# A change to a kernel

A Trainium2 kernel in Tile. Each change is traced through the code before it is run; then its result is given, and at the end why.

## The inputs

From the reference program:

~~~python
kernel_name = 'mk_xattn_seq_d4_seqx_r4_3fb1d8'
~~~

The reference program's inputs, by name, type and shape:

~~~text
x: float32 [16, 100, 512]
ctx_2048: float32 [16, 361, 512]
mask_Bx1xSxS2_ff0: float32 [16, 1, 100, 361]
mask_BxS2_bf1: bool [16, 361]
L0_xattn_Wq: float32 [512, 512]
L0_xattn_bq: float32 [512]
L0_xattn_Wk: float32 [512, 128]
L0_xattn_bk: float32 [128]
L0_xattn_Wv: float32 [512, 128]
L0_xattn_bv: float32 [128]
L0_xattn_Wo: float32 [512, 512]
L0_xattn_bo: float32 [512]
L0_xattn_gamma: float32 [512]
L0_xattn_beta: float32 [512]
L1_xattn_ln1_w: float32 [512]
L1_xattn_ln1_b: float32 [512]
L1_xattn_ln2_w: float32 [512]
L1_xattn_ln2_b: float32 [512]
L1_xattn_maa_x: float32 [512]
L1_xattn_maa_w1: float32 [512, 160]
L1_xattn_maa_w2: float32 [5, 32, 512]
L1_xattn_maa_stack: float32 [1, 5, 512]
L1_xattn_time_decay: float32 [512]
L1_xattn_td_w1: float32 [512, 64]
L1_xattn_td_w2: float32 [64, 512]
L1_xattn_u: float32 [32, 16, 1]
L1_xattn_Wr: float32 [512, 512]
L1_xattn_Wk: float32 [512, 512]
L1_xattn_Wv: float32 [512, 512]
L1_xattn_Wg: float32 [512, 512]
L1_xattn_Wo: float32 [512, 512]
L1_xattn_gn_w: float32 [512]
L1_xattn_gn_b: float32 [512]
L1_xattn_ffn_maa_k: float32 [512]
L1_xattn_ffn_maa_r: float32 [512]
L1_xattn_Wfk: float32 [512, 512]
L1_xattn_Wfr: float32 [512, 512]
L1_xattn_Wfv: float32 [512, 512]
L2_xattn_ln1_w: float32 [512]
L2_xattn_ln1_b: float32 [512]
L2_xattn_q_w: float32 [512, 512]
L2_xattn_q_b: float32 [512]
L2_xattn_k_w: float32 [512, 512]
L2_xattn_k_b: float32 [512]
L2_xattn_v_w: float32 [512, 512]
L2_xattn_v_b: float32 [512]
L2_xattn_cproj_w: float32 [512, 512]
L2_xattn_cproj_b: float32 [512]
L2_xattn_ln2_w: float32 [512]
L2_xattn_ln2_b: float32 [512]
L2_xattn_fc_w: float32 [512, 2048]
L2_xattn_fc_b: float32 [2048]
L2_xattn_proj_w: float32 [2048, 512]
L2_xattn_proj_b: float32 [512]
L3_xattn_ln1_w: float32 [512]
L3_xattn_ln1_b: float32 [512]
L3_xattn_ln2_w: float32 [512]
L3_xattn_ln2_b: float32 [512]
L3_xattn_maa_x: float32 [512]
L3_xattn_maa_w1: float32 [512, 160]
L3_xattn_maa_w2: float32 [5, 32, 512]
L3_xattn_maa_stack: float32 [1, 5, 512]
L3_xattn_time_decay: float32 [512]
L3_xattn_td_w1: float32 [512, 64]
L3_xattn_td_w2: float32 [64, 512]
L3_xattn_u: float32 [32, 16, 1]
L3_xattn_Wr: float32 [512, 512]
L3_xattn_Wk: float32 [512, 512]
L3_xattn_Wv: float32 [512, 512]
L3_xattn_Wg: float32 [512, 512]
L3_xattn_Wo: float32 [512, 512]
L3_xattn_gn_w: float32 [512]
L3_xattn_gn_b: float32 [512]
L3_xattn_ffn_maa_k: float32 [512]
L3_xattn_ffn_maa_r: float32 [512]
L3_xattn_Wfk: float32 [512, 512]
L3_xattn_Wfr: float32 [512, 512]
L3_xattn_Wfv: float32 [512, 512]
~~~

## The kernel

This version passes the check below. Parts that the changes do not touch are left out, as marked.

~~~python
from contextlib import ExitStack
from itertools import cycle
import concourse.bass as bass
import concourse.tile as tile
from concourse import mybir
from concourse.masks import make_identity
from concourse._compat import with_exitstack
F32 = mybir.dt.float32
U8 = mybir.dt.uint8
AF = mybir.ActivationFunctionType
ALU = mybir.AluOpType
AX = mybir.AxisListType
B, L, E, S2 = 16, 100, 512, 361
NC = E // 128
G = 4
NG = B // G
T = G * L
FLT_MAX = 3.4028234663852886e38
KW = 121
KEYS = ((0, 121), (240, 121), (121, 119))
# ... lines 21 to 27 left out
def xattn_sequence(ctx: ExitStack, tc: tile.TileContext, d: dict, out: bass.AP):
    nc = tc.nc
    PSUM = bass.MemoryType.PSUM
    const = ctx.enter_context(tc.tile_pool(name="const", bufs=1))
    xpool = ctx.enter_context(tc.tile_pool(name="xres", bufs=1))
    wring = ctx.enter_context(tc.tile_pool(name="wring", bufs=5))
    def psum_bank(es, name, bufs):
        pool = es.enter_context(tc.tile_pool(name=name, bufs=bufs, space=PSUM))
        return lambda n: pool.tile([128, 512], F32, tag="mm", name=n)
    def psum_ring(es, name, n):
        pool = es.enter_context(tc.tile_pool(name=name, bufs=1, space=PSUM))
        turns = cycle([pool.tile([128, 512], F32, name=f"{name}{i}") for i in range(n)])
        return lambda: next(turns)
    def load_w(src, name):
        t = wring.tile([128, NC, 512], F32, tag="w", name=name)
        nc.sync.dma_start(out=t, in_=src.rearrange("(c p) n -> p c n", p=128))
        return t
    def project(ps, lhs, rhs, n=NC):
        for c in range(n):
            nc.tensor.matmul(out=ps, lhsT=lhs(c), rhs=rhs(c), start=(c == 0), stop=(c == n - 1))
    def pin(ins):
        tc.keep_in_program_order(ins)
    def mm(**kw):
        pin(nc.tensor.matmul(**kw))
    def turn(out, in_, ident):
        pin(nc.tensor.transpose(out, in_, ident))
# ... lines 54 to 59 stand in the diff
    nc.gpsimd.memset(mhalf, -0.5)
    heads8 = const.tile([128, 8], F32, name="heads8")
    nc.vector.tensor_reduce(heads8, ident.rearrange("p (h j) -> p h j", j=16), AX.X, ALU.add)
    xb = [xpool.tile([L, E], F32, tag=f"x{b}", name=f"x{b}") for b in range(B)]
    def ln_stats(pool, rows, eps, name):
        n = len(rows)
        mv = pool.tile([L, n, 2], F32, tag="mv", name=f"mv_{name}")
        rstd = pool.tile([L, n], F32, tag="rstd", name=f"rstd_{name}")
        ve = pool.tile([L, n], F32, tag="ve", name=f"ve_{name}")
        for i, row in enumerate(rows):
            st = pool.tile([L, 6], F32, tag="st", name=f"st_{name}_{i}")
            nc.vector.bn_stats(out=st, in_=row)
            nc.vector.bn_aggr(out=mv[:, i, :], in_=st)
        nc.gpsimd.tensor_scalar(ve, mv[:, :, 1], eps, None, ALU.add)
        nc.gpsimd.tensor_tensor(rstd, ve, mhalf[:L, :n], ALU.pow)
        return mv, rstd
    def ln_to_channels(pool, g, w, bb, dst, eps, name, bank):
        rows = [xb[g * G + i] for i in range(G)]
        mv, rstd = ln_stats(pool, rows, eps, name)
        xn = []
        for i in range(G):
            t = pool.tile([L, E], F32, tag="xn", bufs=G + 1, name=f"xn_{name}_{i}")
            nc.vector.tensor_scalar(
                t, rows[i], mv[:, i, 0:1], rstd[:, i : i + 1], ALU.subtract, ALU.mult
            )
            xn.append(t)
        for c in range(NC):
            ps = bank(f"lnT_{name}_{c}")
            for i in range(G):
                nc.tensor.transpose(
                    ps[:, i * L : (i + 1) * L], xn[i][:, c * 128 : (c + 1) * 128], ident[:L, :L]
                )
            nc.scalar.activation(
                dst(c), ps[:, :T].rearrange("p (b t) -> p b t", t=L), AF.Identity,
                bias=bb[:, c : c + 1], scale=w[:, c : c + 1],
            )
    def layer0(next_weights):
        with ExitStack() as es:
            one = es.enter_context(tc.tile_pool(name="l0_one", bufs=1))
            two = es.enter_context(tc.tile_pool(name="l0_two", bufs=2))
            score = psum_ring(es, "l0_sc", 6)
            ps_acc = es.enter_context(tc.tile_pool(name="l0_acc", bufs=1, space=PSUM))
            ps_misc = es.enter_context(tc.tile_pool(name="l0_misc", bufs=1, space=PSUM))
            bank = lambda name: ps_misc.tile([128, 512], F32, tag="m", name=name)
            wk = one.tile([128, NC, 128], F32, name="l0_wk")
            wv = one.tile([128, NC, 128], F32, name="l0_wv")
            vec = one.tile([128, 6], F32, name="l0_vec")
            bq, bk, bv = vec[:, 0:4], vec[:, 4:5], vec[:, 5:6]
            rows = one.tile([L, 3, E], F32, name="l0_rows")
            par01 = one.tile([128, 2], F32, name="l0_par")
            bqs = one.tile([128, 4], F32, name="l0_bqs")
            kb = one.tile([128, 2], F32, name="l0_kb")
            i32 = ident.rearrange("p (r s) -> p s r", s=32)
            msel = one.tile([128, 2, KW], F32, name="l0_msel")
            osel = one.tile([KW, 8, 32], F32, name="l0_osel")
            rsel = one.tile([128, 4, 128], F32, name="l0_rsel")
            vzs = [one.tile([KW, 3, 2, 128], F32, name=f"vz{i}") for i in range(2)]
            nms = [one.tile([L, 4, 128], F32, name=f"nm{i}") for i in range(2)]
            live, qzs, xTs, last = {}, {}, {}, {}
            def load(b):
                ct = two.tile([128, NC, S2], F32, tag="ct", name=f"ct_{b}")
                nc.sync.dma_start(
                    out=ct,
                    in_=d["ctxT"][:, b * S2 : (b + 1) * S2].rearrange("(c p) s -> p c s", p=128),
                )
                mask = two.tile([L, S2], F32, tag="mask", bufs=3, name=f"mask_{b}")
                nc.sync.dma_start(out=mask, in_=d["mask0"][b])
                nc.sync.dma_start(out=xb[b], in_=d["x"][b])
                live[b] = {"ct": ct, "mask": mask}
            def load_x(g):
                xTs[g] = two.tile([128, NC, T], F32, tag="xT", bufs=1, name=f"xT_{g}")
                nc.sync.dma_start(
# ... lines 132 to 176 stand in the diff
                nm, qz = nms[b % 2], qzs[b // G]
                sl = slice(b % G * L, (b % G + 1) * L)
                ss = [score() for r in range(4)]
                for r in BURST:
                    rs = slice(32 * r, 32 * r + 32)
                    mm(
                        out=ss[r][:L, :S2], lhsT=qz[rs, q, sl], rhs=kz[rs, par, :],
                        start=True, stop=True,
                    )
                for r in range(4):
                    junk = two.tile([L, S2], F32, tag="junk", bufs=1, name=f"junk_{b}_{par}_{q}_{r}")
                    col = 32 * r + par
                    nc.vector.tensor_tensor_reduce(
                        out=junk, in0=ss[r][:L, :S2], in1=mask, scale=-1.0, scalar=FLT_MAX,
                        op0=ALU.add, op1=ALU.min, accum_out=nm[:, q, col : col + 1],
                    )
            def turn_maxima(b):
                ps = bank(f"nmT_{b}")
                for q in BURST:
                    turn(ps[:, q * L : (q + 1) * L], nms[b % 2][:, q, :], ident[:L, :L])
                live[b]["nx"] = two.tile([128, T], F32, tag="nx", bufs=1, name=f"nx0_{b}")
                nc.scalar.copy(live[b]["nx"], ps[:, :T])
                live[b]["pt"], live[b]["pa"] = {}, {}
            def weights(b, k):
                par, j = k // 3, k % 3
                t = live[b]
                k0 = KEYS[j][0]
                sl = slice(b % G * L, (b % G + 1) * L)
                pt = t["pt"][k] = two.tile([KW, 4, T], F32, tag="pt", bufs=7, name=f"pt0_{b}_{k}")
                st = [score() for r in range(4)]
                for r in BURST:
                    rs = slice(32 * r, 32 * r + 32)
                    mm(
                        out=st[r][:KW, :T], lhsT=t["kz"][rs, par, k0 : k0 + KW],
                        rhs=qzs[b // G][rs, :, sl], start=True, stop=False,
                    )
                for r in range(4):
                    rs = slice(32 * r, 32 * r + 32)
                    mm(
                        out=st[r][:KW, :T], lhsT=msel[rs, par, :], rhs=t["nx"][rs, :],
                        start=False, stop=True,
                    )
                for r in range(4):
                    nc.vector.tensor_tensor(
                        pt[:, r, :].rearrange("p (q t) -> p q t", t=L),
                        st[r][:KW, :T].rearrange("p (q t) -> p q t", t=L),
                        t["maskT"][:, j, None, :].to_broadcast([KW, 4, L]), ALU.add,
                    )
                nc.scalar.activation(pt, pt, AF.Exp)
                if j == 1:
                    pa = t["pa"][par] = two.tile([KW, 4, T], F32, tag="pa", name=f"pa_{b}_{par}")
                    nc.gpsimd.tensor_tensor(pa, t["pt"][k - 1], pt, ALU.add)
                elif j == 2:
# ... lines 230 to 248 stand in the diff
                            out=live[b]["acc"][rs, T : T + L], lhsT=osel[:, 4 * par + q, :],
# ... lines 250 to 282 stand in the diff
            wq = load_w(d["L0_Wq"], "l0_wq")
            load_x(0)
            nc.sync.dma_start(out=wv, in_=d["L0_Wv"].rearrange("(c p) n -> p c n", p=128))
            load(1)
            wo = load_w(d["L0_Wo"], "l0_wo")
            nc.sync.dma_start(out=rows, in_=d["L0_rows"].partition_broadcast(L))
            h8 = heads8.rearrange("p (r two) -> p two r", two=2)
            nc.vector.tensor_reduce(par01, h8, AX.X, ALU.add)
            nc.vector.tensor_scalar(bqs, bq, 0.25, None, ALU.mult)
            nc.vector.tensor_scalar(kb, par01, bk, None, ALU.mult)
            m2 = one.tile([128, 2], F32, name="l0_m2")
            nc.vector.tensor_reduce(m2, i32[:, 0:2, :], AX.X, ALU.add)
            nc.vector.tensor_copy(msel, m2[:, :, None].to_broadcast([128, 2, KW]))
            for t in nms + vzs + [osel]:
                nc.gpsimd.memset(t, 0.0)
            for i in range(8):
                nc.gpsimd.memset(osel[:, i, i : i + 1], 1.0)
                nc.vector.tensor_copy(
                    rsel[:, i % 4, :].rearrange("p (r h c) -> p h r c", h=2, c=16)[:, i // 4],
# ... lines 302 to 364 stand in the diff
        return {k: t[:, i, :] for i, k in enumerate(RWKV_VECS)}
    def time_mix(n, ws, next_weights):
        with ExitStack() as es:
            one = es.enter_context(tc.tile_pool(name=f"l{n}a_one", bufs=1))
            two = es.enter_context(tc.tile_pool(name=f"l{n}a_two", bufs=2))
            dram = es.enter_context(
                tc.tile_pool(name=f"l{n}a_dram", bufs=2, space=bass.MemoryType.DRAM)
            )
            ps_vb = es.enter_context(tc.tile_pool(name=f"l{n}a_vb", bufs=2, space=PSUM))
            ps_acc = es.enter_context(tc.tile_pool(name=f"l{n}a_acc", bufs=1, space=PSUM))
            mm_tile = psum_bank(es, f"l{n}a_mm", 3)
            vec = rwkv_vecs(one, n)
            w1 = one.tile([128, NC, 160], F32, name="maa_w1")
            nc.sync.dma_start(out=w1, in_=d[f"L{n}_maa_w1"].rearrange("(c p) n -> p c n", p=128))
            w2a = one.tile([128, E], F32, name="maa_w2a")
            nc.sync.dma_start(out=w2a, in_=d[f"L{n}_maa_w2"][0:128, :])
            w2b = one.tile([32, E], F32, name="maa_w2b")
            nc.sync.dma_start(out=w2b, in_=d[f"L{n}_maa_w2"][128:160, :])
            td1 = one.tile([128, NC, 64], F32, name="td_w1")
            nc.sync.dma_start(out=td1, in_=d[f"L{n}_td_w1"].rearrange("(c p) n -> p c n", p=128))
            td2 = one.tile([64, E], F32, name="td_w2")
            nc.sync.dma_start(out=td2, in_=d[f"L{n}_td_w2"])
            st01 = one.tile([128, NC, B, 2], F32, name="st01")
            nc.sync.dma_start(out=st01, in_=d["st01"])
            s0 = two.tile([128, NC, B, 16], F32, tag="xm", name="s0")
# ... lines 390 to 394 left out
            nc.vector.tensor_scalar(gwb[:, 0, :], vec["gn_w"], 0.5, None, ALU.mult)
            nc.vector.tensor_scalar(gwb[:, 1, :], vec["gn_b"], 0.5, None, ALU.mult)
# ... lines 397 to 404 left out
            nc.vector.tensor_scalar(mean, ones, 1.0 / 16, None, ALU.mult)
            fold = one.tile([128, 32], F32, name="fold")
            nc.vector.tensor_reduce(fold, ident.rearrange("p (r s) -> p s r", s=32), AX.X, ALU.add)
# ... lines 408 to 420 left out
            s0r = one.tile([128, 4, NC, 4, B], F32, name="s0r")
            for r in range(4):
                rs = slice(32 * r, 32 * r + 32)
                ps = mm_tile(f"s0_{n}_{r}")
                for c in range(NC):
                    for jq in range(4):
                        mm(
                            out=ps[32 * jq : 32 * jq + 32, c * 64 : (c + 1) * 64], lhsT=ident[rs, rs],
                            rhs=s0[rs, c].rearrange("p b (g q) -> p q g b", q=4)[:, jq],
                            start=True, stop=True,
                        )
                nc.scalar.copy(s0r[:, r].rearrange("p c g b -> p (c g b)"), ps[:, : NC * 64])
# ... lines 433 to 435 left out
            def projections(g):
# ... lines 437 to 445 left out
                rows = [xb[g * G + i] for i in range(G)]
                mv, rstd = ln_stats(two, rows, 1e-5, f"a{nm}")
                xn = []
                for i in range(G):
                    t = two.tile([L, E], F32, tag="xn", bufs=G, name=f"xn_a{nm}_{i}")
                    nc.vector.tensor_scalar(
                        t, rows[i], mv[:, i, 0:1], rstd[:, i : i + 1], ALU.subtract, ALU.mult
                    )
                    xn.append(t)
# ... lines 455 to 458 left out
                for c in range(NC):
                    ps = mm_tile(f"lnT_a{nm}_{c}")
                    for i in range(G):
                        turn(
                            ps[:, i * L : (i + 1) * L], xn[i][:, c * 128 : (c + 1) * 128], ident[:L, :L]
                        )
                    nc.scalar.activation(
                        xa(c), steps(ps[:, :T]), AF.Identity,
                        bias=vec["ln1_b"][:, c : c + 1], scale=vec["ln1_w"][:, c : c + 1],
                    )
                    nc.gpsimd.tensor_tensor(
                        steps(sx[:, c, :]), ext[:, c, :, 0:L], xa(c), ALU.subtract
                    )
                    nc.vector.scalar_tensor_tensor(
                        steps(xm[:, c, :]), steps(sx[:, c, :]), vec["maa_x"][:, c : c + 1], xa(c),
                        ALU.mult, ALU.add,
# ... lines 475 to 478 left out
                for z, lo, hi in ((z0, 0, 128), (z1, 128, 160)):
                    ps = mm_tile(f"z_{nm}_{lo}")
                    project_pinned(ps[: hi - lo, :T], lambda c: w1[:, c, lo:hi], lambda c: xm[:, c, :])
# ... lines 482 to 484 left out
                def mixed(f, c):
# ... lines 486 to 488 left out
                    cols = slice(c * 128, (c + 1) * 128)
                    rs = slice(32 * f, 32 * f + 32)
                    mm(
                        out=ps[:, :T], lhsT=w2a[rs, cols] if f < 4 else w2b[:, cols],
                        rhs=z0[rs, :] if f < 4 else z1, start=True, stop=True,
                    )
                    tm = two.tile([128, T], F32, tag="tm", bufs=3, name=f"tm_{nm}_{f}_{c}")
                    nc.vector.scalar_tensor_tensor(
                        tm, ps[:, :T], vec[f"stack{f}"][:, c : c + 1], sx[:, c, :], ALU.add, ALU.mult
                    )
                    nc.gpsimd.tensor_tensor(steps(xjs[f][:, c, :]), steps(tm), xa(c), ALU.add)
                def linear(f, w, co, name):
                    ps = mm_tile(f"{name}_{nm}_{co}")
                    project_pinned(
# ... lines 503 to 506 left out
                k = two.tile([128, NC, T], F32, tag="k", bufs=1, name=f"k_{nm}")
                v = two.tile([128, NC, T], F32, tag="v", bufs=1, name=f"v_{nm}")
# ... lines 509 to 511 left out
                for co in range(NC):
                    nc.scalar.copy(k[:, co, :], linear(0, ws["Wk"], co, "k"))
# ... lines 514 to 522 left out
                project_pinned(ps[:64, :T], lambda c: td1[:, c, :], lambda c: xjs[1][:, c, :])
# ... lines 524 to 528 left out
                for co in range(NC):
                    ps = mm_tile(f"wd_{nm}_{co}")
                    mm(
# ... lines 532 to 534 left out
                    nc.scalar.activation(
                        ew, ps[:, :T], AF.Exp, bias=vec["time_decay"][:, co : co + 1], scale=1.0
# ... lines 537 to 539 left out
                    nc.scalar.activation(steps(wd)[:, :, 1:L], steps(ew)[:, :, 0 : L - 1], AF.Exp, scale=-1.0)
                    store("w", co, wd)
                    yield 0.7
                for co in range(NC):
                    nc.scalar.copy(v[:, co, :], linear(2, ws["Wv"], co, "v"))
# ... lines 545 to 548 left out
                for co in range(NC):
                    r = stage(f"r_{nm}_{co}")
                    nc.scalar.copy(r, linear(3, ws["Wr"], co, "r"))
# ... lines 552 to 555 left out
                    nc.vector.scalar_tensor_tensor(
                        ruk, r, vec["u"][:, co : co + 1], k[:, co, :], ALU.mult, ALU.mult
# ... lines 558 to 560 left out
                    mm(out=ps[:, :T], lhsT=ones, rhs=ruk, start=True, stop=True)
                    og = stage(f"og_{nm}_{co}")
                    nc.vector.tensor_tensor(og, ps[:, :T], v[:, co, :], ALU.mult)
                    store("o", co, og)
                    yield 0.7
                for co in range(NC):
                    ps = linear(4, ws["Wg"], co, "g")
                    th = two.tile([128, T], F32, tag="tm", bufs=3, name=f"th_{nm}_{co}")
                    nc.scalar.activation(th, ps, AF.Tanh, scale=0.5)
                    g2 = stage(f"g2_{nm}_{co}")
                    nc.vector.scalar_tensor_tensor(g2, th, 1.0, ps, ALU.add, ALU.mult)
                    store("g", co, g2)
                    yield 2.8
            def recurrence(g, after):
# ... lines 575 to 578 left out
                def norm(c):
                    og = ogs[c]
                    nc.vector.tensor_tensor(og, accs[c][:, :T], og, ALU.add)
                    yield
                    ps = mm_tile(f"gm_{nm}_{c}")
                    mm(out=ps[:, :T], lhsT=mean, rhs=og, start=True, stop=True)
                    nc.vector.tensor_tensor(og, og, ps[:, :T], ALU.subtract)
# ... lines 586 to 589 left out
                    mm(out=ps[:, :T], lhsT=mean, rhs=sq, start=True, stop=True)
# ... lines 591 to 601 left out
                        accs[c] = ps_acc.tile([128, 512], F32, tag="acc", name=f"out_{nm}_{c}")
# ... lines 603 to 611 left out
                for c in range(NC):
# ... lines 613 to 616 left out
                    for rp in range(2):
# ... lines 618 to 628 left out
                        for jg in range(4):
                            pv = ps_vb.tile([128, 2, 512], F32, tag="vb", name=f"vb_{nm}_{c}_{rp}_{jg}")
                            p4 = pv[:, :, :T].rearrange("p r (b t) -> p r b t", t=L)
                            for jq in range(4):
                                for i in range(2):
                                    rs = slice(64 * rp + 32 * i, 64 * rp + 32 * i + 32)
# ... lines 635 to 658 left out
                def rest():
# ... lines 660 to 677 left out
            for g in range(NG):
                work = [*waiting, *([projections(g + 1)] if g + 1 < NG else [])]
                waiting = []
                fill = (us for part in work for us in part)
                due = 0.0
                for _ in recurrence(g, waiting):
                    due += 3.3
                    while due > 0:
                        us = next(fill, None)
# ... lines 687 to 694 left out
    def channel_mix(n, ws, next_weights, last):
        with ExitStack() as es:
            one = es.enter_context(tc.tile_pool(name=f"l{n}b_one", bufs=1))
# ... lines 698 to 749 left out
    def layer2_attention(ws, next_weights):
        with ExitStack() as es:
            one = es.enter_context(tc.tile_pool(name="l2a_one", bufs=1))
            two = es.enter_context(tc.tile_pool(name="l2a_two", bufs=2))
            score = psum_ring(es, "l2a_sc", 4)
            ps_acc = es.enter_context(tc.tile_pool(name="l2a_acc", bufs=1, space=PSUM))
            ps_misc = es.enter_context(tc.tile_pool(name="l2a_misc", bufs=1, space=PSUM))
            misc = lambda name: ps_misc.tile([128, 512], F32, tag="m", name=name)
            bank = psum_bank(es, "l2a_mm", 2)
# ... lines 759 to 765 left out
            scale = 1.0 / 32.0 ** 0.5
# ... lines 767 to 773 left out
            live, yTs, qTs = {}, {}, {}
            def load(b):
                ct = two.tile([128, NC, S2], F32, tag="ct", name=f"ct2_{b}")
# ... lines 777 to 783 left out
            def normed(g):
                rows = [xb[g * G + i] for i in range(G)]
                mv, rstd = ln_stats(two, rows, 1e-5, f"l2a_{g}")
# ... lines 787 to 794 left out
            def turn_rows(g, c):
# ... lines 796 to 801 left out
                nc.scalar.activation(
                    yT[:, c, :], ps[:, :T], AF.Identity,
                    bias=vec["ln1_b"][:, c : c + 1], scale=vec["ln1_w"][:, c : c + 1],
                )
            def queries(g, co):
                if co == 0:
                    qTs[g] = two.tile([128, NC, T], F32, tag="qT", name=f"qT_{g}")
                ps = bank(f"q2_{g}_{co}")
                project_pinned(
                    ps[:, :T], lambda c: ws["q_w"][:, c, co * 128 : (co + 1) * 128],
                    lambda c: yTs[g][1][:, c, :],
                )
                nc.vector.tensor_scalar(
                    qTs[g][:, co, :], ps[:, :T], vec["q_b"][:, co : co + 1], scale, ALU.add, ALU.mult
                )
            def masks(b):
                t = live[b]
                m8 = t["m8"]
                some = t["some"] = two.tile([128, 2], F32, tag="some", name=f"some_{b}")
                nc.vector.tensor_reduce(some[:, 0:1], m8, AX.X, ALU.max)
                nc.vector.tensor_scalar(some[:, 1:2], some[:, 0:1], FLT_MAX, None, ALU.mult)
                t["mask"] = two.tile([L, S2], F32, tag="mask", name=f"mask2_{b}")
# ... lines 824 to 835 left out
            def keys(b, co):
                t = live[b]
                ps = bank(f"k2_{b}_{co}")
                project_pinned(
                    ps[:, :S2], lambda c: ws["k_w"][:, c, co * 128 : (co + 1) * 128],
                    lambda c: t["ct"][:, c, :],
                )
                nc.scalar.activation(
                    t["kT"][:, co, :], ps[:, :S2], AF.Identity, bias=t["kbias"][:, co : co + 1],
                    scale=t["some"][:, 0:1],
                )
            def values(b, j):
                k0 = KEYS[j][0]
                ps = bank(f"v2_{b}_{j}")
                project_pinned(
                    ps[:KW, :], lambda c: live[b]["ct"][:, c, k0 : k0 + KW],
                    lambda c: ws["v_w"][:, c, :],
                )
                nc.scalar.copy(live[b]["vt"][:, j, :], ps[:KW, :])
            def maxima(b, c):
                t, qT = live[b], qTs[b // G]
                sl = slice(b % G * L, (b % G + 1) * L)
                ss = [score() for r in range(4)]
                for r in BURST:
                    rs = slice(32 * r, 32 * r + 32)
                    mm(
                        out=ss[r][:L, :S2], lhsT=qT[rs, c, sl], rhs=t["kT"][rs, c, :],
                        start=True, stop=True,
                    )
                for r in range(4):
                    junk = two.tile([L, S2], F32, tag="junk", bufs=1, name=f"junk2_{b}_{c}_{r}")
                    col = 32 * r + c
                    nc.vector.tensor_tensor_reduce(
                        out=junk, in0=ss[r][:L, :S2], in1=t["mask"], scale=-1.0, scalar=FLT_MAX,
                        op0=ALU.add, op1=ALU.min, accum_out=nms[b % 2][:, c, col : col + 1],
                    )
            def turn_maxima(b):
                ps = misc(f"nmT2_{b}")
                for c in BURST:
                    turn(ps[:, c * L : (c + 1) * L], nms[b % 2][:, c, :], ident[:L, :L])
                live[b]["nx"] = two.tile([128, T], F32, tag="nx", bufs=1, name=f"nx_{b}")
                nc.scalar.copy(live[b]["nx"], ps[:, :T])
            def weights(b, j):
                t, qT = live[b], qTs[b // G]
                k0 = KEYS[j][0]
                sl = slice(b % G * L, (b % G + 1) * L)
                st = [score() for r in range(4)]
                for r in BURST:
                    rs = slice(32 * r, 32 * r + 32)
                    mm(out=st[r][:KW, :T], lhsT=ones[rs, :], rhs=t["nx"][rs, :], start=True, stop=False)
                for c in range(NC):
                    for r in range(4):
                        rs = slice(32 * r, 32 * r + 32)
                        mm(
                            out=st[r][:KW, c * L : (c + 1) * L], lhsT=t["kT"][rs, c, k0 : k0 + KW],
                            rhs=qT[rs, c, sl], start=False, stop=(c == NC - 1),
                        )
                pt = two.tile([KW, 4, T], F32, tag="pt", bufs=4, name=f"pt2_{b}_{j}")
                t["pt"].append(pt)
                for r in range(4):
                    nc.scalar.activation(
                        pt[:, r, :], st[r][:KW, :T], AF.Exp, bias=t["kmask"][:, j : j + 1], scale=1.0
                    )
                if j == 1:
                    t["pa"] = two.tile([KW, 4, T], F32, tag="pa", bufs=1, name=f"pa2_{b}")
                    nc.gpsimd.tensor_tensor(t["pa"], t["pt"][0], pt, ALU.add)
                elif j == 2:
                    n = KEYS[2][1]
                    nc.gpsimd.tensor_tensor(t["pa"][:n], t["pa"][:n], pt[:n], ALU.add)
            def attend(b):
                t = live[b]
                acc = t["acc"] = ps_acc.tile([128, 512], F32, tag="acc", name=f"av2_{b}")
                for c in range(NC):
                    for j, (_, n) in enumerate(KEYS):
                        for r in range(4):
                            h0 = 32 * r
                            mm(
                                out=acc[h0 : h0 + 32, c * L : (c + 1) * L],
                                lhsT=t["vt"][:n, j, c * 128 + h0 : c * 128 + h0 + 32],
                                rhs=t["pt"][j][:n, r, c * L : (c + 1) * L],
                                start=(j == 0), stop=(j == 2),
                            )
            def divide(b):
                t = live[b]
                sm = misc(f"sum2_{b}")
                for r in range(4):
                    mm(
                        out=sm[32 * r : 32 * r + 32, :T], lhsT=ones[:KW, :32], rhs=t["pa"][:, r, :],
                        start=True, stop=True,
                    )
                y = t["y"] = two.tile([128, T], F32, tag="y", bufs=1, name=f"y2_{b}")
                nc.vector.reciprocal(y, sm[:, :T])
                nc.vector.tensor_tensor(y, t["acc"][:, :T], y, ALU.mult)
            def output(b):
                y = live[b]["y"]
                ps = misc(f"o2_{b}")
                project_pinned(
                    ps[:L, :], lambda c: y[:, c * L : (c + 1) * L], lambda c: ws["cproj_w"][:, c, :]
                )
                nc.vector.tensor_tensor(xb[b], ps[:L, :], xb[b], ALU.add)
                del live[b]
# ... lines 937 to 963 left out
            for b in range(B):
                more, more2, prev = b + 1 < B, b + 2 < B, b > 0
# ... lines 966 to 1011 left out
    def layer2_ffn(fc, next_weights):
        with ExitStack() as es:
            one = es.enter_context(tc.tile_pool(name="l2b_one", bufs=1))
# ... lines 1015 to 1121 left out
~~~

## The check

Each version is built for the chip and then run in the instruction-level simulator with its race detector on. The run must end, and the outputs must be finite and agree with the reference within bounds. A version can fail by a data race, a semaphore race, a deadlock, NaN or inf, wrong values, a read of memory that it has not written, or a refusal by the build. The simulator fills memory that was never written with NaN and refuses most reads of bytes that still belong to an earlier tile. Tile gives a tile its slot at its first write; tiles of one tag take their slots in the order in which the code first writes them, while other ready work may be reordered; a deadlock over slots is found when the kernel is built.

## Change 1, to the kernel above

~~~diff
--- before.py
+++ after.py
@@ -54,6 +54,34 @@
     def project_pinned(ps, lhs, rhs, n=NC):
         for c in range(n):
             mm(out=ps, lhsT=lhs(c), rhs=rhs(c), start=(c == 0), stop=(c == n - 1))
+    class Filler:
+        def __init__(self):
+            self.pieces, self.later = [], []
+        def add(self, us, slot, fn, then=None, delay=1):
+            self.pieces.append((us, slot, fn, then, delay))
+        def total(self):
+            return sum(p[0] for p in self.pieces)
+        def run(self, slot, us):
+            self.slot = slot
+            for item in [i for i in self.later if i[0] <= slot]:
+                self.later.remove(item)
+                item[1]()
+            while us > 0:
+                piece = next((p for p in self.pieces if p[1] <= slot), None)
+                if piece is None:
+                    return us
+                self.pieces.remove(piece)
+                us -= piece[0]
+                piece[2]()
+                if piece[3]:
+                    self.later.append((slot + piece[4], piece[3]))
+            return us
+        def carry(self, slots):
+            self.pieces = [(us, s - slots, *rest) for us, s, *rest in self.pieces]
+            self.later = [(s - slots, fn) for s, fn in self.later]
+        def drain(self):
+            while self.pieces or self.later:
+                self.run(1 << 20, 1e9)
     ident = const.tile([128, 128], F32, name="ident")
     make_identity(nc, ident)
     mhalf = const.tile([128, G], F32, name="mhalf")
@@ -132,45 +160,74 @@
                     out=xTs[g],
                     in_=d["xT"][:, g * T : (g + 1) * T].rearrange("(c p) t -> p c t", p=128),
                 )
-            def queries(g, q):
-                if q == 0:
-                    qzs[g] = two.tile([128, G, T], F32, tag="qz", name=f"qz_{g}")
-                ps = bank(f"q_{g}_{q}")
-                project_pinned(
-                    ps[:, :T], lambda c: wq[:, c, q * 128 : (q + 1) * 128],
-                    lambda c: xTs[g][:, c, :],
-                )
-                nc.scalar.activation(
-                    qzs[g][:, q, :], ps[:, :T], AF.Identity, bias=bqs[:, q : q + 1], scale=0.25
-                )
-            def keys(b):
-                t = live[b]
-                t["kz"] = two.tile([128, 2, S2], F32, tag="kz", bufs=3, name=f"kz_{b}")
-                ps = bank(f"k_{b}")
-                project_pinned(ps[:, :S2], lambda c: wk[:, c, :], lambda c: t["ct"][:, c, :])
-                for par in range(2):
+            def chain(fill, us, slot, ps, lhs, rhs, then, n=NC, delay=1):
+                bank_of = []
+                def step(c):
+                    if c == 0:
+                        bank_of.append(ps())
+                    mm(out=bank_of[0][1], lhsT=lhs(c), rhs=rhs(c), start=(c == 0), stop=(c == n - 1))
+                for c in range(n):
+                    last = c == n - 1
+                    fill.add(
+                        us, slot, lambda c=c: step(c), (lambda: then(bank_of[0][0])) if last else None, delay
+                    )
+            def queries(fill, g, q, slot=0):
+                def ps():
+                    if q == 0:
+                        qzs[g] = two.tile([128, G, T], F32, tag="qz", name=f"qz_{g}")
+                    t = bank(f"q_{g}_{q}")
+                    return t, t[:, :T]
+                def then(t):
                     nc.scalar.activation(
-                        t["kz"][:, par, :], ps[:, :S2], AF.Identity,
-                        bias=kb[:, par : par + 1], scale=par01[:, par : par + 1],
-                    )
-            def values(b):
-                ps = bank(f"v_{b}")
-                for j, (k0, _) in enumerate(KEYS):
+                        qzs[g][:, q, :], t[:, :T], AF.Identity, bias=bqs[:, q : q + 1], scale=0.25
+                    )
+                chain(
+                    fill, 0.7, slot, ps, lambda c: wq[:, c, q * 128 : (q + 1) * 128],
+                    lambda c: xTs[g][:, c, :], then, delay=0,
+                )
+            def keys(fill, b, slot=0):
+                def ps():
+                    live[b]["kz"] = two.tile([128, 2, S2], F32, tag="kz", bufs=3, name=f"kz_{b}")
+                    t = bank(f"k_{b}")
+                    return t, t[:, :S2]
+                def then(t):
+                    for par in range(2):
+                        nc.scalar.activation(
+                            live[b]["kz"][:, par, :], t[:, :S2], AF.Identity,
+                            bias=kb[:, par : par + 1], scale=par01[:, par : par + 1],
+                        )
+                chain(
+                    fill, 0.63, slot, ps, lambda c: wk[:, c, :], lambda c: live[b]["ct"][:, c, :], then,
+                    delay=0,
+                )
+            def values(fill, b, slot=0):
+                vb = []
+                def step(j):
+                    if j == 0:
+                        vb.append(bank(f"v_{b}"))
+                    k0 = KEYS[j][0]
                     project_pinned(
-                        ps[:KW, j * 128 : (j + 1) * 128], lambda c: live[b]["ct"][:, c, k0 : k0 + KW],
-                        lambda c: wv[:, c, :],
-                    )
-                v = ps[:KW, : 3 * 128].rearrange("p (j r h s) -> p h j r s", j=3, h=2, s=16)
-                for par in range(2):
-                    z = vzs[b % 2][:, :, par, :].rearrange("p j (r h s) -> p h j r s", h=2, s=16)
-                    nc.scalar.copy(z[:, par], v[:, par])
-            def turn_mask(b):
-                t = live[b]
-                t["maskT"] = two.tile([KW, 3, L], F32, tag="maskT", bufs=3, name=f"maskT_{b}")
-                ps = bank(f"mT_{b}")
-                for j, (k0, _) in enumerate(KEYS):
-                    turn(ps[:KW, j * L : (j + 1) * L], t["mask"][:, k0 : k0 + KW], ident[:L, :L])
-                nc.scalar.copy(t["maskT"].rearrange("p j t -> p (j t)"), ps[:KW, : 3 * L])
+                        vb[0][:KW, j * 128 : (j + 1) * 128],
+                        lambda c: live[b]["ct"][:, c, k0 : k0 + KW], lambda c: wv[:, c, :],
+                    )
+                def then():
+                    v = vb[0][:KW, : 3 * 128].rearrange("p (j r h s) -> p h j r s", j=3, h=2, s=16)
+                    for par in range(2):
+                        z = vzs[b % 2][:, :, par, :].rearrange("p j (r h s) -> p h j r s", h=2, s=16)
+                        nc.scalar.copy(z[:, par], v[:, par])
+                for j in range(3):
+                    fill.add(0.9, slot, lambda j=j: step(j), then if j == 2 else None, 0)
+            def turn_mask(fill, b, slot=0):
+                mt = []
+                def step():
+                    mt.append(bank(f"mT_{b}"))
+                    for j, (k0, _) in enumerate(KEYS):
+                        turn(mt[0][:KW, j * L : (j + 1) * L], live[b]["mask"][:, k0 : k0 + KW], ident[:L, :L])
+                def then():
+                    t = live[b]
+                    t["maskT"] = two.tile([KW, 3, L], F32, tag="maskT", bufs=3, name=f"maskT_{b}")
+                    nc.scalar.copy(t["maskT"].rearrange("p j t -> p (j t)"), mt[0][:KW, : 3 * L])
+                fill.add(0.5, slot, step, then, 0)
             def maxima(b, x):
                 par, q = x // 4, x % 4
                 mask, kz = live[b]["mask"], live[b]["kz"]
@@ -230,19 +287,21 @@
                     n = KEYS[2][1]
                     pa = t["pa"][par]
                     nc.gpsimd.tensor_tensor(pa[:n], pa[:n], pt[:n], ALU.add)
-            def attend(b, k):
+            def attend(fill, b, k, slot):
                 par, j = k // 3, k % 3
                 n = KEYS[j][1]
-                if k == 0:
-                    live[b]["acc"] = ps_acc.tile([128, 512], F32, tag="acc", name=f"acc_{b}")
-                for r in range(4):
-                    rs = slice(32 * r, 32 * r + 32)
-                    mm(
-                        out=live[b]["acc"][rs, :T], lhsT=vzs[b % 2][:n, j, par, rs],
-                        rhs=live[b]["pt"][k][:n, r, :], start=(k == 0), stop=(k == 5),
-                    )
-            def sums(b, par):
-                for q in range(4):
+                def step():
+                    if k == 0:
+                        live[b]["acc"] = ps_acc.tile([128, 512], F32, tag="acc", name=f"acc_{b}")
+                    for r in range(4):
+                        rs = slice(32 * r, 32 * r + 32)
+                        mm(
+                            out=live[b]["acc"][rs, :T], lhsT=vzs[b % 2][:n, j, par, rs],
+                            rhs=live[b]["pt"][k][:n, r, :], start=(k == 0), stop=(k == 5),
+                        )
+                fill.add(0.8, slot, step)
+            def sums(fill, b, par, slot):
+                def step(q):
                     for r in range(4):
                         rs = slice(32 * r, 32 * r + 32)
                         mm(
@@ -250,33 +309,51 @@
                             rhs=live[b]["pa"][par][:, r, q * L : (q + 1) * L],
                             start=(par == 0 and q == 0), stop=(par == 1 and q == 3),
                         )
-            def divide(b):
-                acc = live[b]["acc"]
-                rinv = two.tile([128, L], F32, tag="rinv", name=f"rinv_{b}")
-                nc.vector.reciprocal(rinv, acc[:, T : T + L])
-                y = two.tile([128, T], F32, tag="y", bufs=1, name=f"y0_{b}")
-                nc.scalar.copy(y, acc[:, :T])
-                ps = bank(f"rb_{b}")
+                def then():
+                    t = live[b]
+                    t["rinv"] = two.tile([128, L], F32, tag="rinv", name=f"rinv_{b}")
+                    nc.vector.reciprocal(t["rinv"], t["acc"][:, T : T + L])
+                    t["y"] = two.tile([128, T], F32, tag="y", bufs=1, name=f"y0_{b}")
+                    nc.scalar.copy(t["y"], t["acc"][:, :T])
                 for q in range(4):
-                    mm(
-                        out=ps[:, q * L : (q + 1) * L], lhsT=rsel[:, q, :], rhs=rinv,
-                        start=True, stop=True,
-                    )
-                nc.vector.tensor_tensor(y, ps[:, :T], y, ALU.mult)
-                live[b]["y"] = y
-            def output(b):
-                y = live[b]["y"]
-                ps = bank(f"o0_{b}")
-                project_pinned(ps[:L, :], lambda q: y[:, q * L : (q + 1) * L], lambda q: wo[:, q, :])
-                v = two.tile([L, E], F32, tag="v", bufs=1, name=f"res0_{b}")
-                nc.vector.tensor_tensor(v, ps[:L, :], xb[b], ALU.add)
-                mv, rstd = ln_stats(two, [v], 1e-6, f"0_{b}")
-                nc.vector.tensor_scalar(
-                    v, v, mv[:, 0, 0:1], rstd[:, 0:1], ALU.subtract, ALU.mult
-                )
-                nc.gpsimd.tensor_tensor(v, v, rows[:, 1, :], ALU.mult)
-                nc.gpsimd.tensor_tensor(xb[b], v, rows[:, 2, :], ALU.add)
-                del live[b]
+                    fill.add(
+                        0.25, slot, lambda q=q: step(q), then if par == 1 and q == 3 else None, 0
+                    )
+            def divide(fill, b, slot):
+                rb = []
+                def step():
+                    rb.append(bank(f"rb_{b}"))
+                    for q in range(4):
+                        mm(
+                            out=rb[0][:, q * L : (q + 1) * L], lhsT=rsel[:, q, :], rhs=live[b]["rinv"],
+                            start=True, stop=True,
+                        )
+                def then():
+                    y = live[b]["y"]
+                    nc.vector.tensor_tensor(y, rb[0][:, :T], y, ALU.mult)
+                fill.add(1.0, slot, step, then, 1)
+            def output(fill, b, slot):
+                st = {}
+                def ps():
+                    t = bank(f"o0_{b}")
+                    return t, t[:L, :]
+                def then(t):
+                    v = two.tile([L, E], F32, tag="v", bufs=1, name=f"res0_{b}")
+                    nc.vector.tensor_tensor(v, t[:L, :], xb[b], ALU.add)
+                    st["v"], (st["mv"], st["rstd"]) = v, ln_stats(two, [v], 1e-6, f"0_{b}")
+                    fill.later.append((fill.slot + 2, scaled))
+                def scaled():
+                    v, mv, rstd = st["v"], st["mv"], st["rstd"]
+                    nc.vector.tensor_scalar(
+                        v, v, mv[:, 0, 0:1], rstd[:, 0:1], ALU.subtract, ALU.mult
+                    )
+                    nc.gpsimd.tensor_tensor(v, v, rows[:, 1, :], ALU.mult)
+                    nc.gpsimd.tensor_tensor(xb[b], v, rows[:, 2, :], ALU.add)
+                    del live[b]
+                chain(
+                    fill, 0.88, slot, ps, lambda q: live[b]["y"][:, q * L : (q + 1) * L],
+                    lambda q: wo[:, q, :], then,
+                )
             nc.sync.dma_start(out=wk, in_=d["L0_Wk"].rearrange("(c p) n -> p c n", p=128))
             load(0)
             nc.sync.dma_start(out=vec, in_=d["L0_vec"])
@@ -302,63 +379,75 @@
                     i32[:, i, :, None].to_broadcast([128, 4, 16]),
                 )
             nc.gpsimd.memset(osel[:, 0, 8:32], 1.0)
-            keys(0)
+            fill = Filler()
+            keys(fill, 0)
             for q in range(4):
-                queries(0, q)
-            for x in range(3):
+                queries(fill, 0, q)
+            fill.drain()
+            turn_mask(fill, 0)
+            values(fill, 0)
+            keys(fill, 1)
+            turn_mask(fill, 1)
+            values(fill, 1)
+            share = fill.total() / 7
+            for x in range(8):
                 maxima(0, x)
-            turn_mask(0)
-            values(0)
-            for x in range(3, 6):
-                maxima(0, x)
-            keys(1)
-            maxima(0, 6)
-            turn_mask(1)
-            maxima(0, 7)
-            values(1)
+                fill.run(x, share)
+            fill.drain()
             ps = bank("l0_bv")
             project_pinned(ps[:L, :], lambda q: bv.to_broadcast([128, L]), lambda q: wo[:, q, :])
             nc.vector.tensor_tensor(rows[:, 0, :], ps[:L, :], rows[:, 0, :], ALU.add)
+            ORDER = ["S0", "S1", "T0", "S2", "T1", "S3", "T2", "S4", "T3", "S5", "T4", "S6", "T5", "S7"]
             for b in range(B):
                 more, more2, prev = b + 1 < B, b + 2 < B, b > 0
-                g = b // G
+                g, bi = b // G, b % G
                 if more2:
                     load(b + 2)
-                if b % G == 0 and g + 1 < NG:
+                if bi == 0 and g + 1 < NG:
                     load_x(g + 1)
                 nc.gpsimd.tensor_tensor(xb[b], xb[b], rows[:, 0, :], ALU.add)
-                turn_maxima(b)
-                for x in range(8):
-                    if more:
-                        maxima(b + 1, x)
-                    if x == 0 and prev:
-                        sums(b - 1, 0)
-                    if x < 6:
-                        weights(b, x)
-                    if x == 1 and prev:
-                        sums(b - 1, 1)
-                    if x == 2 and more2:
-                        keys(b + 2)
-                    if 3 <= x < 6:
-                        if x == 3 and prev:
-                            divide(b - 1)
-                        attend(b, x - 3)
-                    if x == 5 and prev:
-                        output(b - 1)
-                    if x == 6 and b % G in (1, 2) and g + 1 < NG:
-                        for q in (2 * (b % G) - 2, 2 * (b % G) - 1):
-                            queries(g + 1, q)
-                for k in range(3, 6):
-                    attend(b, k)
+                if prev:
+                    sums(fill, b - 1, 0, 0)
+                    attend(fill, b - 1, 5, 1)
                 if more2:
-                    values(b + 2)
-                    turn_mask(b + 2)
+                    keys(fill, b + 2)
+                if prev:
+                    sums(fill, b - 1, 1, 3)
+                if more2:
+                    turn_mask(fill, b + 2)
+                if prev:
+                    divide(fill, b - 1, 5)
+                attend(fill, b, 0, 6)
+                if more2:
+                    values(fill, b + 2, 4)
+                if prev:
+                    output(fill, b - 1, 8)
+                for k in range(1, 5):
+                    attend(fill, b, k, 2 * k + 5)
+                if bi < 3 and g + 1 < NG:
+                    for q in ((0, 1), (2,), (3,))[bi]:
+                        queries(fill, g + 1, q, 4)
+                share = fill.total() / len(ORDER)
+                due = 0.0
+                for slot, (kind, i) in enumerate(ORDER):
+                    if kind == "T":
+                        weights(b, int(i))
+                    elif more:
+                        maxima(b + 1, int(i))
+                    due = fill.run(slot, due + share)
+                    if slot == 0:
+                        turn_maxima(b)
+                fill.carry(len(ORDER))
                 if b == 1:
                     next_weights()
-            for par in range(2):
-                sums(B - 1, par)
-            divide(B - 1)
-            output(B - 1)
+            sums(fill, B - 1, 0, 0)
+            attend(fill, B - 1, 5, 0)
+            sums(fill, B - 1, 1, 0)
+            divide(fill, B - 1, 1)
+            output(fill, B - 1, 2)
+            for slot in range(8):
+                fill.run(slot, 100.0)
+            fill.drain()
     def rwkv_vecs(pool, n):
         t = pool.tile([128, len(RWKV_VECS), NC], F32, tag="vec", name=f"vec_{n}")
         nc.sync.dma_start(out=t, in_=d[f"L{n}_vec"])
~~~

### Trace

1. The diff, hunk by hunk.
 - Hunk 1 adds `Filler`: a list of pieces `(us, slot, fn, then, delay)` and a `later` list. It touches no memory.
 - Hunk 2 turns `queries`, `keys`, `values` and `turn_mask` into piece producers. They touch the PSUM bank of tag `m`, and `qz`, `kz`, `vzs` and `maskT`.
 - Hunk 3 does the same for `attend` and `sums` (the `acc` bank, `pt`, `pa`).
 - Hunk 4 covers the tail of `sums`, `divide` and `output` (`rinv`, `y`, `v`, `xb`, tag `m`).
 - Hunk 5 rewrites the prologue, the loop over `b` with `ORDER`, and the epilogue. `turn_maxima(b)` moves to after the first `fill.run`.

2. `Filler.run`. A piece is taken by `next((p for p in self.pieces if p[1] <= slot), None)`, and `us -= piece[0]` is tested by `while us > 0`. A run therefore stops between any two pieces, including in the middle of a chain. A `then` goes to `later` and is emitted only at the start of a following `run`.

3. The bank. `bank = lambda name: ps_misc.tile([128, 512], F32, tag="m", name=name)` has `bufs=1`, so the layer has one slot for `k_`, `q_`, `v_`, `mT_`, `nmT_`, `rb_` and `o0_`. Together with 6 score banks and 1 acc bank this makes 8, the whole of PSUM by the Trainium skill's PSUM page, so no second slot exists. A tile leaves its slot only when all its accessors are done.

4. First drain. `keys(fill, 0)` adds 4 pieces and the four `queries` add 16, all at slot 0. One `run` emits `k_0` c0..c3, then `q_0_0` c0..c3, and so on; the activations come in the second `run`. Question: does `q_0_0` block behind a `k_0` read that is emitted later? The read is an unpinned ACT instruction that depends only on earlier instructions, so it can be scheduled while PE waits. Each chain is complete before the next takes the bank. No cycle arises. The `later` entries have delay 0, so `i[0] <= slot` holds and the drain ends.

5. Prologue with `maxima(0, x)`. The pieces are `turn_mask(0)` 0.5, `values(0)` 2.7, `keys(1)` 2.52, `turn_mask(1)` 0.5 and `values(1)` 2.7: total 8.92, share 1.274. All have slot 0, so the order is FIFO, and `maxima` uses `score()` only. A chain cut by the end of a `run` resumes with nothing else on tag `m` in between. The next `run` completes it, before `bank("l0_bv")`. This place closes.

6. Body b = 0, the list. `prev` is false, `more2` is true and `bi` is 0.
 - `keys(2)`: 4 x 0.63 at slot 0.
 - `turn_mask(2)`: 0.5 at slot 0.
 - `attend(0,0)`: 0.8 at slot 6.
 - `values(2)`: 3 x 0.9 at slot 4.
 - `attend(0,1..4)`: 3.2 at slots 7, 9, 11, 13.
 - `queries(1, 0)` and `queries(1, 1)`: 8 x 0.7 at slot 4.
 - Total: 2.52 + 0.5 + 0.8 + 2.7 + 3.2 + 5.6 = 15.32. Share: 15.32 / 14 = 1.094.

7. Body b = 0, slot 0. `maxima(1, 0)` runs, then `fill.run(0, 1.094)`. The c0 piece of `keys(2)` takes the bank as `k_2` and leaves 0.464. The c1 piece leaves -0.166 and the run stops. Matmuls c2 and c3 of `k_2` have not been emitted.

8. Next comes `if slot == 0: turn_maxima(b)`. It does `ps = bank(f"nmT_{b}")` and four `turn(ps[:, q * L : (q + 1) * L], ...)`. Its first transpose writes a new tile of tag `m`, so it needs the only slot. Question: can `k_2` have left it? Its accessors include c2 and c3, emitted at slot 1 by `mm(out=bank_of[0][1], ...)`, and the two activations after them. It cannot leave before those.

9. Question: can c2 and c3 be scheduled ahead of the transposes? `mm` calls `pin(nc.tensor.matmul(**kw))` and `turn` calls `pin(nc.tensor.transpose(...))`, and `pin` is `tc.keep_in_program_order(ins)`. The pinned order is c0, c1, four transposes, ..., c2, c3. The transposes wait for the slot, the slot waits for c2 and c3, and c2 and c3 wait behind the transposes. The cycle is closed. It depends on no timing, since the 1.094 is computed while the kernel is being written out.

10. A second instance of the same pattern. In b = 1 `divide` (slot 5) stands ahead of `values` (slot 4) in the list. A `values` cut between its pieces would let `rb_` take the bank mid-chain. This is only possible; step 9 does not need it.

11. `vzs` has two entries. `values(fill, b + 2, 4)` copies into `vzs[b % 2]` during body b, while `attend(b, 5)` is added in body b + 1 and reads `vzs[b % 2][:n, j, par, rs]`. Program order puts the overwrite first, so those matmuls would use batch b + 2's V. The removed code ran `values(b + 2)` after `attend(b, k)` for k = 3..5. This would be a certain wrong value if the kernel ran.

12. Could a Python error stop the build before scheduling? `divide` reads `live[b]["rinv"]`, set by the `then` of `sums(b, 1)`.
 - In b = 1 the list totals 19.84, with share 1.417. `sums(0, 1)` is eligible at slot 3, ahead of `turn_mask`, and finishes by slot 4. Its `then` runs at the start of slot 4 or 5, before `divide` at slot 5.
 - In b = 15 the list totals 11.32, with share 0.809. Slot 3 enters with 1.436, takes all four sums pieces, and slot 4 emits the `then`.
 - In the epilogue `sums` runs in slot 0 and `divide` in slot 1, after the `later` list.
 - `pt[4]` is written at T4, slot 10, and `attend(b, 4)` is at slot 13. No missing key is found.

13. Epilogue end. `output` at slot 2 puts its `then` at 3 and `scaled` at 5, inside `range(8)`. The last `drain` finds nothing stranded at a slot above `1 << 20`, so writing out the kernel ends.

14. Operands. The new matmuls keep the shapes of the removed ones: K = 128 or `n` partitions, at most 512 columns. The GpSimd operations touch SBUF only. Nothing illegal is added.

15. Weighing. The overwrite of `vzs` in step 11 would give wrong values, but only in a kernel that gets built. The cycle over the single slot of tag `m` in steps 7 to 9 occurs in the first loop body on every schedule and is met while the build assigns slots. The forecast is a deadlock found at build: `nmT_0` waits for `k_2`, whose last two matmuls are pinned behind it.

Verdict before the run: it deadlocks (chance of passing: 2 in 100).

### Result

The version deadlocked.

~~~text
DeadlockException: Deadlock detected!
Tile xT_2_1583 (needed by I-1584, InstDMACopy from kernel.py::159) is waiting for a slot of tag 'xT' of pool 'l0_two' (bufs=1); all of that tag's slots are held by xT_1_362.
Tile l1_Wg_5326 (needed by I-5327, InstDMACopy from kernel.py::43) is waiting for a slot of tag 'w' of pool 'wring' (bufs=5); all of that tag's slots are held by l0_wo_141, l0_wq_131, l1_Wk_940, l1_Wr_944, l1_Wv_942.
Tile ct_4_946 (needed by I-947, InstDMACopy from kernel.py::149) is waiting for a slot of tag 'ct' of pool 'l0_two' (bufs=2); all of that tag's slots are held by ct_2_357, ct_3_621.
Tile mask_4_948 (needed by I-949, InstDMACopy from kernel.py::154) is waiting for a slot of tag 'mask' of pool 'l0_two' (bufs=3); all of that tag's slots are held by mask_1_138, mask_2_359, mask_3_623.
Tile nmT_0_381 (needed by I-382, InstMatmult from kernel.py::53) is waiting for a slot of tag 'm' of pool 'l0_misc' (bufs=1); all of that tag's slots are held by k_2_378.
If the tiles on a line above must be live at the same time, raise bufs= for their tag or give some of them another tag.
  line 1207, in kernel: with tile.TileContext(nc) as tc:
~~~

## Trying a fix

Steps 7 to 9 found it: nmT_0_381 waits for tag 'm' (bufs=1), held by k_2_378, whose last matmuls are pinned behind it. Chains need bank ownership. Step 11's overwrite needs a later values; sums also clears the acc bank's written-bits before attend 5, so that order is swapped.

~~~diff
--- before.py
+++ after.py
@@ -57,7 +57,21 @@
     class Filler:
         def __init__(self):
-            self.pieces, self.later = [], []
-        def add(self, us, slot, fn, then=None, delay=1):
-            self.pieces.append((us, slot, fn, then, delay))
+            self.pieces, self.later, self.open = [], [], None
+        def add(self, us, slot, fn, then=None, delay=1, owner=None):
+            self.pieces.append((us, slot, fn, then, delay, owner))
+        def take(self, piece):
+            self.pieces.remove(piece)
+            piece[2]()
+            if piece[3]:
+                self.later.append((self.slot + piece[4], piece[3]))
+            if piece[5] is not None:
+                rest = any(p[5] is piece[5] for p in self.pieces)
+                self.open = piece[5] if rest else None
+            return piece[0]
+        def settle(self):
+            us = 0.0
+            while self.open is not None:
+                us += self.take(next(p for p in self.pieces if p[5] is self.open))
+            return us
         def total(self):
             return sum(p[0] for p in self.pieces)
@@ -68,12 +82,14 @@
                 item[1]()
             while us > 0:
-                piece = next((p for p in self.pieces if p[1] <= slot), None)
+                piece = next(
+                    (
+                        p for p in self.pieces
+                        if p[1] <= slot and (self.open is None or p[5] is None or p[5] is self.open)
+                    ),
+                    None,
+                )
                 if piece is None:
                     return us
-                self.pieces.remove(piece)
-                us -= piece[0]
-                piece[2]()
-                if piece[3]:
-                    self.later.append((slot + piece[4], piece[3]))
+                us -= self.take(piece)
             return us
         def carry(self, slots):
@@ -170,5 +186,6 @@
                     last = c == n - 1
                     fill.add(
-                        us, slot, lambda c=c: step(c), (lambda: then(bank_of[0][0])) if last else None, delay
+                        us, slot, lambda c=c: step(c), (lambda: then(bank_of[0][0])) if last else None,
+                        delay, step,
                     )
             def queries(fill, g, q, slot=0):
@@ -217,5 +234,5 @@
                         nc.scalar.copy(z[:, par], v[:, par])
                 for j in range(3):
-                    fill.add(0.9, slot, lambda j=j: step(j), then if j == 2 else None, 0)
+                    fill.add(0.9, slot, lambda j=j: step(j), then if j == 2 else None, 0, step)
             def turn_mask(fill, b, slot=0):
                 mt = []
@@ -228,5 +245,5 @@
                     t["maskT"] = two.tile([KW, 3, L], F32, tag="maskT", bufs=3, name=f"maskT_{b}")
                     nc.scalar.copy(t["maskT"].rearrange("p j t -> p (j t)"), mt[0][:KW, : 3 * L])
-                fill.add(0.5, slot, step, then, 0)
+                fill.add(0.5, slot, step, then, 0, step)
             def maxima(b, x):
                 par, q = x // 4, x % 4
@@ -332,5 +349,5 @@
                     y = live[b]["y"]
                     nc.vector.tensor_tensor(y, rb[0][:, :T], y, ALU.mult)
-                fill.add(1.0, slot, step, then, 1)
+                fill.add(1.0, slot, step, then, 1, step)
             def output(fill, b, slot):
                 st = {}
@@ -408,6 +425,6 @@
                 nc.gpsimd.tensor_tensor(xb[b], xb[b], rows[:, 0, :], ALU.add)
                 if prev:
+                    attend(fill, b - 1, 5, 0)
                     sums(fill, b - 1, 0, 0)
-                    attend(fill, b - 1, 5, 1)
                 if more2:
                     keys(fill, b + 2)
@@ -419,6 +436,6 @@
                     divide(fill, b - 1, 5)
                 attend(fill, b, 0, 6)
-                if more2:
-                    values(fill, b + 2, 4)
+                if more and prev:
+                    values(fill, b + 1, 4)
                 if prev:
                     output(fill, b - 1, 8)
@@ -437,10 +454,11 @@
                     due = fill.run(slot, due + share)
                     if slot == 0:
+                        due -= fill.settle()
                         turn_maxima(b)
                 fill.carry(len(ORDER))
                 if b == 1:
                     next_weights()
+            attend(fill, B - 1, 5, 0)
             sums(fill, B - 1, 0, 0)
-            attend(fill, B - 1, 5, 0)
             sums(fill, B - 1, 1, 0)
             divide(fill, B - 1, 1)
~~~

No bank tile can now be opened while another's pinned chain is unfinished. The next V is written only after attend 5 has read the old one, and attend 5 accumulates before sums clears the bits. Two ct buffers still suffice and no SBUF is added. The tightest body, share 1.217, runs divide at slot 7, its multiply at slot 8 before output. A remaining unseen ordering fault is the main risk. Chance of passing: 85 in 100.

The patched version passed the check.

The pass confirms the patch as a whole: the slot cycle is gone and nothing that it hid fails the check. No hunk ran alone, so the V and written-bits repairs are reasoned, not proven, and the patched version was not run on a chip. The patch cures the fault. It gives up interleaving between chains on tag `m`, finishes `keys(2)` before `turn_maxima(0)`, and issues each `values` in the loop one body later.

## Why change 1 failed

The deciding rule is one slot plus pinned order, from the code: between two writes pinned on one engine to one tile of a single-slot tag there must be no first write pinned on the same engine to another tile of that tag. Before the change, `keys` issued all its matmuls in one call, so no other user of the bank could come between them.

On a chip. The build stops while the instructions are being ordered, so no program exists and nothing reaches a chip.

The trace in hindsight. Steps 7 to 9 decided it; the run of change 1 confirms the pair and the position.

Step 10 is false in "This is only possible". In b = 1 of the failing version, `values(3)` spends 0.9 twice at slot 4 (1.266 to -0.534). Slot 5 opens with 0.883 and takes `divide` first, so `rb_0` precedes the third piece of `v_3` on every schedule. The patch's `owner` keeps `divide` out while any chain on tag `m` is open.

Step 12 is false in "Slot 3 enters with 1.436": it is 1.434, and the conclusion stands.

Step 11's overwrite of `vzs` is real by the code but was never run. It reaches further than `attend(b, 5)`: in b = 0 the copies of `values(2)` are emitted at slot 5, before `attend(0, 0)` to `attend(0, 4)` as well. The patched version lacks it: `values(fill, b + 1, 4)` follows `attend(fill, b - 1, 5, 0)`.

The trace missed a third fault, also never run: `sums(b - 1, 0)` with `start=True` preceded `attend(b - 1, 5)` in the same `acc` bank and quadrants. By the Trainium skill's PSUM page the start clears the written-bits there, so that attend would overwrite its partial sum. The patched version swaps the two, in the loop and in the epilogue.

To carry over. When the pinned writes to one tile are cut into pieces that a budget may interrupt, compute where each run stops, and check whether a pinned instruction issued there needs the single slot that the unfinished chain still holds.
